# Gated linear recurrence followed by a top-two mixture-of-experts layer

A Trainium2 kernel in raw Bass, and a series of changes to it. Each change is traced through the code, then its result is given.

The kernel splits eight sequences into five chunks of 2, 4, 4, 4 and 2 groups, each group holding 512 tokens. For each group it normalises, projects, applies tanh gates and Gelu, runs a scan, adds the residual, normalises again and routes every token to two of eight experts. The gpsimd queue gathers routed tokens in blocks of 128 and later gathers the expert rows back for the combine step. The gpsimd queue walks the blocks in order, every other engine walks one common tick schedule in program order, and counting semaphores carry the order between engines and between dependent instructions of one engine. Small rings such as `xg`, `rows_out`, `state` and `value` are reused under those counts.

## The inputs

The reference program's inputs, by name, type and shape:

~~~text
L0_attn_x: float32 [8, 1024, 128]
L0_attn_w_norm: float32 [128]
L0_attn_W_in: float32 [128, 384]
L0_attn_lambda_log: float32 [128]
L0_attn_W_out: float32 [128, 128]
L0_ffn_w1: float32 [8, 512, 128]
L0_ffn_w2: float32 [8, 128, 256]
L0_ffn_router_w: float32 [8, 128]
~~~

## The kernel

This version passes the check below. Parts that the changes do not touch are left out, as marked.

~~~python
import concourse.bass as bass
from concourse import mybir
from contextlib import ExitStack
F32 = mybir.dt.float32
BF16 = mybir.dt.bfloat16
I32 = mybir.dt.int32
ALU = mybir.AluOpType
ACT = mybir.ActivationFunctionType
AX = mybir.AxisListType
P = 128
D = 128
E = 8
INTER = 256
SEQ = 1024
GROUP = 512
TPG = GROUP // P
SEQ_GROUPS = SEQ // GROUP
CHUNK_SEQS = (1, 2, 2, 2, 1)
CHUNKS = len(CHUNK_SEQS)
GROUPS = [SEQ_GROUPS * q for q in CHUNK_SEQS]
TILES = [TPG * g for g in GROUPS]
BLOCKS = [2 * t + E - 1 for t in TILES]
FIRST_GROUP = [sum(GROUPS[:c]) for c in range(CHUNKS + 1)]
FIRST_BLOCK = [sum(BLOCKS[:c]) for c in range(CHUNKS + 1)]
ALL_BLOCKS = FIRST_BLOCK[CHUNKS]
MAX_GROUPS, MAX_TILES, MAX_BLOCKS = max(GROUPS), max(TILES), max(BLOCKS)
ROWS_RING = 4
GATHER_RING = 8
W_STRIDE = 2 * INTER + 2 * D
W_TURNS = 12
RESULTS_AFTER = GATHER_RING + 4
HOTS = 4
HOT_RING = 8
RMS_EPS = 1e-6
LN_EPS = 1e-5
LOWEST = -3.0e38
RSQRT_MAGIC = float(0x5F3759DF)
def mixer_parts(c):
    groups, parts = GROUPS[c], []
    hot_ticks = 2 * TILES[c] // HOTS
    hots = -4 - hot_ticks
    parts += [(-3, "token_lists", 0), (-4, "block_experts", 0), (-5, "exps", 0)]
    parts += [(hots + q, "hots", q) for q in range(hot_ticks)]
    parts += [(hots + 1 + q, "hot_sums", q) for q in range(hot_ticks)]
    parts += [(hots - 4, "rank", 0), (hots - 2, "slots", 0), (hots - 1, "slots", 1)]
    parts += [(hots - 7, "pick", 0), (hots - 6, "pick", 1)]
    logits = hots - 7 - groups
    for g in range(groups):
        parts += [(logits - 3 + g, "x1", g), (logits - 1 + g, "turn_x1", g), (logits + g, "logits", g)]
    parts += [(logits - 5, "x1_stats", 0), (logits - 4, "x1_stats", 1)]
    recur = logits - 7 - 3 * groups
    for g in range(groups):
        at = recur + 3 * g
        parts += [(at, "recur", g), (at + 1, "scan", g), (at + 3, "mix", g), (at + 4, "residual", g)]
        if g % SEQ_GROUPS == 0:
            parts += [(at - 2, "gelu", g)]
        first = recur - 8 + 3 * g
        parts += [(first - 3, "normalise", g), (first - 1, "turn_x", g)]
        parts += [(first + k, "project", (g, k)) for k in range(3)]
    parts += [(recur - 13, "rms", 0), (recur - 12, "rms", 1)]
    parts += [(recur - 13 - groups + g, "squares", g) for g in range(groups)]
    return parts
def combine_parts(c):
    parts = [(9, "weights", 0)]
    for g in range(GROUPS[c]):
        at = 14 + 8 * g
        parts += [(at, "first", g), (at + 1, "second", g), (at + 2, "out_bn", g), (at + 6, "out", g)]
    parts = [p for p in parts if p[1] != "out"]
    parts += [(at + 3, "out_stats", 0), (at + 4, "out_stats", 1)]
    parts += [(at + 5 + g, "out", g) for g in range(GROUPS[c])]
    return parts
def schedule():
    ticks = {}
    for c in reversed(range(CHUNKS)):
        for t, name, arg in mixer_parts(c):
            ticks.setdefault(FIRST_BLOCK[c] + t, []).append((name, c, arg))
    free = 0
    for c in range(CHUNKS):
        parts = sorted(combine_parts(c), key=lambda part: part[0])
        base = max(FIRST_BLOCK[c + 1], free - parts[0][0])
        for t, name, arg in parts:
# ... lines 82 to 87 left out
FIRST_TICK, END_TICK, SCHEDULE = schedule()
BANK_T_USES = [part for t in range(FIRST_TICK, END_TICK) for part in SCHEDULE.get(t, ())
               if part[0] in ("turn_x", "turn_x1", "mix")]
TURNS = [part for part in BANK_T_USES if part[0] != "mix"]
def run_parts(tick, work):
    for name, c, arg in SCHEDULE.get(tick, ()):
        if name in work:
            work[name](c, arg)
def run_blocks(tick, lags):
    for lag, work in lags:
        n = tick - lag
        if 0 <= n < ALL_BLOCKS:
            c = max(c for c in range(CHUNKS) if FIRST_BLOCK[c] <= n)
            work(c, n - FIRST_BLOCK[c], n)
def moe_layer(nc, x, w_norm, w_in, lambda_log, w_out, w1, w2, router_w, out):
    x_rows = x.rearrange("b t d -> (b t) d")
    out_rows = out.rearrange("b t d -> (b t) d")
    def group_view(rows, g):
        r0 = g * GROUP
        return rows[r0:r0 + GROUP, :].rearrange("(p j) d -> p (j d)", j=TPG)
    x1_dram = [nc.dram_tensor(f"x1_rows_{c}", [GROUP * GROUPS[c], D], F32, kind="Internal").ap() for c in range(CHUNKS)]
    slot_dram = [nc.dram_tensor(f"slot_rows_{c}", [BLOCKS[c] * P, D], F32, kind="Internal").ap()
                 for c in range(CHUNKS)]
    with ExitStack() as ctx:
        def sb(name, shape, dt=F32):
            return ctx.enter_context(nc.sbuf_tensor(name, shape, dt))
        def bank(name):
            return ctx.enter_context(nc.psum_tensor(name, [P, 512], F32))
        def sem(name):
            return ctx.enter_context(nc.semaphore(name))
# ... lines 118 to 129 left out
        lane_iota = sb("lane_iota", [P, P])
        block_iota = sb("block_iota", [P, MAX_BLOCKS])
        token_f = sb("token_f", [P, MAX_TILES])
        first_key = sb("first_key", [P, MAX_TILES, E])
        block_no = sb("block_no", [P, MAX_BLOCKS, E])
        x_in = sb("x_in", [P, 2, MAX_TILES, D])
        square_junk = sb("square_junk", [P, MAX_TILES, D])
        sumsq = sb("sumsq", [P, MAX_TILES])
        rms_inv = sb("rms_inv", [P, MAX_TILES])
        nr_half, nr_tmp = ([sb(f"{name}_{k}", [P, MAX_TILES]) for k in range(3)] for name in ("nr_half", "nr_tmp"))
        nr_int = [sb(f"nr_int_{k}", [P, MAX_TILES], I32) for k in range(3)]
        x_norm = sb("x_norm", [P, 2, GROUP])
        x_norm_t = sb("x_norm_t", [P, 2, GROUP])
        tanh_a = sb("tanh_a", [P, MAX_GROUPS, GROUP])
        tanh_r = sb("tanh_r", [P, MAX_GROUPS, GROUP])
        value = sb("value", [P, SEQ_GROUPS, GROUP])
        gelu_v = sb("gelu_v", [P, SEQ_GROUPS, GROUP])
        gate_a = sb("gate_a", [P, GROUP])
        u1 = sb("u1", [P, GROUP])
        u2 = sb("u2", [P, GROUP])
        state = sb("state", [P, 2, GROUP])
        z = sb("z", [P, MAX_TILES, D])
        stats = sb("stats", [P, MAX_TILES, 6])
        mean = [sb(f"mean_{k}", [P, MAX_TILES]) for k in range(2)]
        mean_diff = [sb(f"mean_diff_{k}", [P, MAX_TILES]) for k in range(2)]
        var = [sb(f"var_{k}", [P, MAX_TILES]) for k in range(2)]
        rstd = sb("rstd", [P, MAX_TILES])
        neg_mean_rstd = sb("neg_mean_rstd", [P, MAX_TILES])
        x1 = [sb(f"x1_{k}", [P, MAX_TILES, D]) for k in range(3)]
        x1_t = sb("x1_t", [P, 2, GROUP])
        logits = sb("logits", [P, MAX_TILES, E])
        top1 = sb("top1", [P, MAX_TILES])
# ... lines 162 to 253 left out
        rank_read = sem("rank_read")
        rows_stored = [sem(f"rows_stored_{k}") for k in range(ROWS_RING)]
        og_ready = [sem(f"og_ready_{g}") for g in range(MAX_GROUPS)]
        s_done = sem("s_done")
        out_stats = sem("out_stats")
        fin_ready = sem("fin_ready")
        out_stored = [sem(f"out_stored_{c}") for c in range(CHUNKS)]
        dve_step = sem("dve_step")
        def fills(ring, k, blocks):
            return (blocks - k + ring - 1) // ring
        def og_fills(c, g):
            return 16 * 2 * TPG * sum(g < GROUPS[h] for h in range(c))
        def project_bank(c, k):
            return (ps_p, ps_h[0], ps_h[1])[k] if c == 0 else ps_p
        def w_bank(q):
            return (ps_y, ps_u)[q % 2]
        block = ctx.enter_context(nc.Block())
        @block.sync
        def _(sp):
            def load_x(c):
                if c >= 2:
                    sp.wait_ge(z_ready, FIRST_GROUP[c - 1])
                for g in range(GROUPS[c]):
                    sp.dma_start(x_in[:, c % 2, g * TPG:(g + 1) * TPG, :].rearrange("p j d -> p (j d)"),
                                 group_view(x_rows, FIRST_GROUP[c] + g)).then_inc(x_loaded[c], 16)
            def next_x(c, g):
                if g == GROUPS[c] - 1 and c + 2 < CHUNKS:
                    load_x(c + 2)
            def store_x1(c, g):
                sp.wait_ge(x1_ready, FIRST_GROUP[c] + g + 1)
                sp.dma_start(group_view(x1_dram[c], g),
                             x1[c % 3][:, g * TPG:(g + 1) * TPG, :].rearrange("p j d -> p (j d)")
                             ).then_inc(x1_stored[c], 16)
            def store_block(c, b, n):
                sp.wait_ge(rows_ready, n + 1)
                sp.dma_start(slot_dram[c][b * P:(b + 1) * P, :], rows_out[:, n % ROWS_RING, :]
                             ).then_inc(rows_stored[n % ROWS_RING], 16)
            def store_out(c, g):
                sp.wait_ge(fin_ready, FIRST_GROUP[c] + g + 1)
                sp.dma_start(group_view(out_rows, FIRST_GROUP[c] + g),
                             fin[:, g * TPG:(g + 1) * TPG, :].rearrange("p j d -> p (j d)")
                             ).then_inc(out_stored[c], 16)
            load_x(0)
            with nc.allow_non_contiguous_dma(reason="the router's 1024 weights, once"):
                sp.dma_start(router_t[:], router_w.rearrange("e d -> d e")).then_inc(w_ready, 16)
            sp.dma_start(w_in_raw[:], w_in).then_inc(w_ready, 16)
            sp.dma_start(w_norm_sb[:], w_norm.rearrange("(d o) -> d o", o=1)).then_inc(w_ready, 16)
            sp.dma_start(lam_log[:], lambda_log.rearrange("(d o) -> d o", o=1)).then_inc(w_ready, 16)
            sp.dma_start(w_out_raw[:], w_out).then_inc(w_ready, 16)
            load_x(1)
            sp.dma_start(w1_raw, w1.rearrange("e (k p) d -> p (e k) d", p=P)).then_inc(experts_in, 16)
            sp.dma_start(w2_raw[:].rearrange("p (e k) i -> p e (k i)", k=2), w2.rearrange("e p i -> p e i")
                         ).then_inc(experts_in, 16)
            for t in range(FIRST_TICK, END_TICK):
                run_blocks(t, ((3, store_block),))
                run_parts(t, {"residual": next_x, "x1": store_x1, "out": store_out})
            for c in range(CHUNKS):
                sp.wait_ge(out_stored[c], 16 * GROUPS[c])
        @block.gpsimd
        def _(gp):
            nc.gpsimd.memset(ident[:], 0.0).then_inc(consts_step, 1)
            nc.gpsimd.memset(before[:], 1.0).then_inc(consts_step, 1)
            gp.wait_ge(consts_step, 2)
            nc.gpsimd.affine_select(out=ident[:], in_=ident[:], compare_op=ALU.not_equal, fill=1.0, base=0,
                                    pattern=[[-1, P]], channel_multiplier=1).then_inc(consts_ready, 1)
            nc.gpsimd.affine_select(out=before[:], in_=before[:], compare_op=ALU.is_gt, fill=0.0, base=0,
                                    pattern=[[1, P]], channel_multiplier=-1).then_inc(consts_ready, 1)
            nc.gpsimd.memset(ones[:], 1.0).then_inc(consts_ready, 1)
            nc.gpsimd.memset(one_row[:], 1.0).then_inc(consts_ready, 1)
            for rows in picked.values():
                nc.gpsimd.memset(rows[:], 0.0).then_inc(consts_ready, 1)
            small = dict(allow_small_or_imprecise_dtypes=True)
            nc.gpsimd.iota(lane_iota[:], pattern=[[1, P]], base=0, channel_multiplier=0, **small).then_inc(consts_ready, 1)
            nc.gpsimd.iota(block_iota[:], pattern=[[1, MAX_BLOCKS]], base=0, channel_multiplier=0,
                           **small).then_inc(consts_ready, 1)
            nc.gpsimd.iota(token_f[:].rearrange("p (g j) -> p g j", j=TPG),
                           pattern=[[GROUP, MAX_GROUPS], [1, TPG]], base=0, channel_multiplier=TPG,
                           **small).then_inc(consts_ready, 1)
            nc.gpsimd.iota(first_key[:], pattern=[[0, MAX_TILES], [-1, E]], base=E, channel_multiplier=0,
                           **small).then_inc(consts_ready, 1)
            nc.gpsimd.iota(block_no[:], pattern=[[1, MAX_BLOCKS], [0, E]], base=0, channel_multiplier=0,
                           **small).then_inc(consts_ready, 1)
            def gather_block(c, b, n):
                if b == 0:
                    gp.wait_ge(x1_stored[c], 16 * GROUPS[c])
                    gp.wait_ge(tokens_known, c + 1)
                if n >= GATHER_RING:
                    gp.wait_ge(xg_turned, n - GATHER_RING + 1)
                gp.indirect_dma_start(xg[n % GATHER_RING][:], None, x1_dram[c],
                                      bass.IndirectOffsetOnAxis(ap=token_of[c % 2][:, b:b + 1], axis=0)
                                      ).then_inc(xg_ready[n % GATHER_RING], 16)
            def gather_result(c, m):
                k, i = m % 2, m // 2
                if m == 0:
                    for place in range(ROWS_RING):
                        gp.wait_ge(rows_stored[place], 16 * fills(ROWS_RING, place, FIRST_BLOCK[c + 1]))
                if c >= 1 and m % (2 * TPG) == 0:
                    gp.wait_ge(s_done, FIRST_GROUP[c - 1] + min(m // (2 * TPG) + 1, GROUPS[c - 1]))
                gp.indirect_dma_start(og[:, k, i, :], None, slot_dram[c],
                                      bass.IndirectOffsetOnAxis(ap=slot_i[c % 3][:, k, i:i + 1], axis=0)
                                      ).then_inc(og_ready[i // TPG], 16)
            results = [(c, m) for c in range(CHUNKS) for m in range(2 * TILES[c])]
            for c in range(CHUNKS):
                for b in range(BLOCKS[c]):
                    n = FIRST_BLOCK[c] + b
                    gather_block(c, b, n)
                    if results and n >= FIRST_BLOCK[results[0][0] + 1] + RESULTS_AFTER:
                        gather_result(*results.pop(0))
            for c, m in results:
                gather_result(c, m)
        PE = mybir.EngineType.PE
        CONSTS = 9 + len(picked)
        @block.tensor
        def _(pe):
            pe.wait_ge(consts_ready, CONSTS)
            pe.wait_ge(w_ready, 16 * 5)
            def free_bank_t(part):
                at = BANK_T_USES.index(part)
                if at and BANK_T_USES[at - 1][0] == "mix":
                    pe.wait_ge(z_ready, sum(use[0] == "mix" for use in BANK_T_USES[:at]))
                elif at:
                    pe.wait_ge(turn_copied, sum(use[0] != "mix" for use in BANK_T_USES[:at]))
            def turn_x(c, g):
                n = FIRST_GROUP[c] + g
                pe.wait_ge(xn_ready, n + 1)
                free_bank_t(("turn_x", c, g))
                t = ps_t[:].rearrange("p (q j) -> p j q", j=TPG)
                for j in range(TPG):
                    last = nc.tensor.transpose(t[:, j, :], x_norm[:, n % 2, j * D:(j + 1) * D], ident[:])
                last.then_inc(turned, 1)
            def project(c, g_k):
                g, k = g_k
                n = FIRST_GROUP[c] + g
                m = 3 * n + k
                if k == 0:
                    pe.wait_ge(turn_copied, TURNS.index(("turn_x", c, g)) + 1)
                if c >= 1:
                    pe.wait_ge(gates_ready, m)
                elif m >= 3:
                    pe.wait_ge(gates_ready, m - 2)
                nc.tensor.matmul(project_bank(c, k)[:], w_in_sb[:, k * D:(k + 1) * D], x_norm_t[:, n % 2, :],
                                 start=True, stop=True).then_inc(proj_ready, 1)
            def mix(c, g):
                n = FIRST_GROUP[c] + g
                pe.wait_ge(state_ready, n + 1)
                free_bank_t(("mix", c, g))
                st = state[:, n % 2, :].rearrange("p (q j) -> p j q", j=TPG)
                for j in range(TPG):
                    last = nc.tensor.matmul(ps_t[:, j * D:(j + 1) * D], st[:, j, :], w_out_sb[:],
                                            start=True, stop=True)
                last.then_inc(mixed, 1)
            def turn_x1(c, g):
                pe.wait_ge(x1_ready, FIRST_GROUP[c] + g + 1)
                free_bank_t(("turn_x1", c, g))
                for j in range(TPG):
                    last = nc.tensor.transpose(ps_t[:, j * P:(j + 1) * P], x1[c % 3][:, g * TPG + j, :], ident[:])
                last.then_inc(turned, 1)
            def logits_of(c, g):
                n = FIRST_GROUP[c] + g
                pe.wait_ge(turn_copied, TURNS.index(("turn_x1", c, g)) + 1)
                if c >= 1 and g == 0:
                    pe.wait_ge(tokens_known, c)
                for j in range(TPG):
                    last = nc.tensor.matmul(ps_logits[:, g * TPG + j, :], x1_t[:, n % 2, j * P:(j + 1) * P],
                                            router_t[:], start=True, stop=True)
                last.then_inc(logits_done, 1)
            def rank(c, _):
                tiles, picks = TILES[c], picked[TILES[c]]
                pe.wait_ge(logits_read, c + 1)
                pe.wait_ge(picked_ready, c + 1)
                nc.tensor.matmul(ps_rank[:, 0:tiles + 1, :], before[:], picks[:], start=True, stop=False)
                for i in range(tiles):
                    rest = tiles - i
                    last = nc.tensor.matmul(ps_rank[:, i + 1:tiles + 1, :], ones[:],
                                            picks[:, i:i + 1, :].to_broadcast([P, rest, E]),
                                            start=False, stop=(i == tiles - 1))
                last.then_inc(rank_ready, 1)
            def hot_sums(c, q):
                if q == 0:
                    pe.wait_ge(rank_read, c + 1)
                for m in range(q * HOTS, (q + 1) * HOTS):
                    n = 2 * FIRST_GROUP[c] * TPG + m
                    pe.wait_ge(hot_ready, n + 1)
                    nc.tensor.matmul(ps_token[:, 0:BLOCKS[c]], lane_hot[:, n % HOT_RING, :],
                                     block_hot[:, n % HOT_RING, 0:BLOCKS[c]],
                                     start=(m == 0), stop=(m == 2 * TILES[c] - 1)).then_inc(hot_used, 1)
            def turn_weights(_, q):
                if q == 0:
                    pe.wait_ge(experts_in, 32)
                if q >= 2:
                    pe.wait_ge(w_t_ready, q - 1)
                for j in range(4):
                    m = 4 * q + j
                    raw = w1_raw[:, m, :] if m < 4 * E else w2_raw[:, m - 4 * E, :]
                    last = nc.tensor.transpose(w_bank(q)[:, j * P:(j + 1) * P], raw, ident[:])
                last.then_inc(w_turned, 1)
# ... lines 450 to 461 left out
            def turn_rows(c, b, n):
                pe.wait_ge(xg_ready[n % GATHER_RING], 16 * (n // GATHER_RING + 1))
                if b == 0 and n >= 1:
                    pe.wait_ge(xg_t_ready, n)
                nc.tensor.transpose(ps_x[:, 0:P], xg[n % GATHER_RING][:], ident[:]).then_inc(xg_turned, 1)
            def down(c, b, n):
                pe.wait_ge(y_t_ready, n + 1)
                at = weights_at.pop(n)
                for j in range(2):
                    last = nc.tensor.matmul(ps_u[:, 0:D], y_t[:, n % 2, j * P:(j + 1) * P],
                                            w_t[:, bass.ds(at + (2 * INTER + j * D), D)],
                                            start=(j == 0), stop=(j == 1))
                last.then_inc(u_ready, 1)
            def turn_y(c, b, n):
                pe.wait_ge(y_ready, n + 1)
                for j in range(2):
                    last = nc.tensor.transpose(ps_y[:, j * P:(j + 1) * P], y[:, n % 2, j * P:(j + 1) * P], ident[:])
                last.then_inc(y_turned, 1)
# ... lines 480 to 485 left out
        def _(act):
            act.wait_ge(w_ready, 16 * 5)
            nc.scalar.activation(lam[:], lam_log[:], ACT.Sigmoid).then_inc(lam_ready, 1)
            def squares(c, g):
                act.wait_ge(x_loaded[c], 16 * GROUPS[c])
                if c >= 1 and g == 0:
                    act.wait_ge(xn_ready, FIRST_GROUP[c - 1] + 1)
                for i in range(g * TPG, (g + 1) * TPG):
                    last = nc.scalar.activation(square_junk[:, i, :], x_in[:, c % 2, i, :], ACT.Square,
                                                accum_out=sumsq[:, i:i + 1])
                last.then_inc(sumsq_ready, 1)
            def copy_xn(c, g):
                n = FIRST_GROUP[c] + g
                act.wait_ge(turned, TURNS.index(("turn_x", c, g)) + 1)
                if n >= 2:
                    act.wait_ge(proj_ready, 3 * (n - 1))
                nc.scalar.copy(x_norm_t[:, n % 2, :], ps_t[:]).then_inc(turn_copied, 1)
            def gates(c, g_k):
                g, k = g_k
                n = FIRST_GROUP[c] + g
                act.wait_ge(proj_ready, 3 * n + k + 1)
                if k < 2:
                    if n >= MAX_GROUPS:
                        act.wait_ge(state_ready, n - MAX_GROUPS + 1)
                    nc.scalar.activation((tanh_a, tanh_r)[k][:, n % MAX_GROUPS, :], project_bank(c, k)[:], ACT.Tanh,
                                         scale=0.5).then_inc(gates_ready, 1)
                else:
                    if n >= SEQ_GROUPS:
                        act.wait_ge(gelu_ready, n // SEQ_GROUPS)
                    nc.scalar.copy(value[:, n % SEQ_GROUPS, :], project_bank(c, k)[:]).then_inc(gates_ready, 1)
            def gelu(c, g):
                n = FIRST_GROUP[c] + g
                act.wait_ge(gates_ready, 3 * (n + SEQ_GROUPS))
                if n >= 1:
                    act.wait_ge(state_ready, n)
                nc.scalar.activation(gelu_v[:].rearrange("p a b -> p (a b)"),
                                     value[:].rearrange("p a b -> p (a b)"), ACT.Gelu).then_inc(gelu_ready, 1)
            def x1_of(c, g):
                act.wait_ge(x1_stats, c + 1)
                if c >= 3 and g == 0:
                    act.wait_ge(x1_stored[c - 3], 16 * GROUPS[c - 3])
                    act.wait_ge(s_done, FIRST_GROUP[c - 2])
                for i in range(g * TPG, (g + 1) * TPG):
                    last = nc.scalar.activation(x1[c % 3][:, i, :], z[:, i, :], ACT.Identity,
                                                bias=neg_mean_rstd[:, i:i + 1], scale=rstd[:, i:i + 1])
                last.then_inc(x1_ready, 1)
            def copy_x1(c, g):
                n = FIRST_GROUP[c] + g
                act.wait_ge(turned, TURNS.index(("turn_x1", c, g)) + 1)
                if n >= 2:
                    act.wait_ge(logits_done, n - 1)
                nc.scalar.copy(x1_t[:, n % 2, :], ps_t[:]).then_inc(turn_copied, 1)
            def exps(c, _):
                tiles = TILES[c]
                act.wait_ge(shifted_ready, c + 1)
                nc.scalar.activation(exp_logits[c % 3][:, 0:tiles, :], shifted[c % 2][:, 0:tiles, :], ACT.Exp)
                nc.scalar.activation(exp_gap[c % 3][:, 0:tiles], top_gap[c % 2][:, 0:tiles], ACT.Exp
                                     ).then_inc(exps_ready, 1)
            def copy_weights(_, q):
                w_v = w_t[:].rearrange("p (e n) -> p e n", n=W_STRIDE)
                act.wait_ge(w_turned, q + 1)
                if q < E:
                    nc.scalar.copy(w_v[:, q, 0:2 * INTER], w_bank(q)[:]).then_inc(w_t_ready, 1)
                else:
                    m = 2 * (q - E)
                    nc.scalar.copy(w_v[:, m:m + 2, 2 * INTER:W_STRIDE],
                                   w_bank(q)[:].rearrange("p (e k) -> p e k", e=2)).then_inc(w_t_ready, 1)
            def copy_rows(c, b, n):
                act.wait_ge(xg_turned, n + 1)
                nc.scalar.copy(xg_t[:, n % 2, :], ps_x[:, 0:P]).then_inc(xg_t_ready, 1)
            def gate(c, b, n):
                act.wait_ge(h_ready, n + 1)
                nc.scalar.activation(silu[:, n % 2, :], ps_h[n % 2][:, 0:INTER], ACT.Silu).then_inc(silu_ready, 1)
            def copy_y(c, b, n):
                act.wait_ge(y_turned, n + 1)
                nc.scalar.copy(y_t[:, n % 2, :], ps_y[:, 0:INTER]).then_inc(y_t_ready, 1)
            def copy_out(c, b, n):
                act.wait_ge(u_ready, n + 1)
                if n >= ROWS_RING:
                    act.wait_ge(rows_stored[n % ROWS_RING], 16 * (n // ROWS_RING))
                nc.scalar.copy(rows_out[:, n % ROWS_RING, :], ps_u[:, 0:D]).then_inc(rows_ready, 1)
            def out_of(c, g):
                act.wait_ge(out_stats, c + 1)
                if c >= 1 and g == 0:
                    act.wait_ge(out_stored[c - 1], 16 * GROUPS[c - 1])
                for i in range(g * TPG, (g + 1) * TPG):
                    last = nc.scalar.activation(fin[:, i, :], s[:, i, :], ACT.Identity,
                                                bias=out_shift[:, i:i + 1], scale=out_rstd[:, i:i + 1])
                last.then_inc(fin_ready, 1)
# ... lines 575 to 580 left out
        def _(dve):
            steps = [0]
            def mark(ins):
                ins.then_inc(dve_step, 1)
                steps[0] += 1
            def after_marks():
                dve.wait_ge(dve_step, steps[0])
            def link(ins):
                mark(ins)
                after_marks()
            def root_seed(k, dst, src, eps, scale):
                half, whole = nr_half[k][:, 0:dst.shape[1]], nr_int[k][:, 0:dst.shape[1]]
                link(nc.vector.tensor_scalar(half, src, scale, eps, ALU.mult, ALU.add))
                link(nc.vector.tensor_scalar(whole, half.bitcast(I32), 1, None, ALU.arith_shift_right))
                mark(nc.vector.tensor_scalar(dst.bitcast(I32), whole, -1.0, RSQRT_MAGIC, ALU.mult, ALU.add))
                mark(nc.vector.tensor_scalar(half, half, -0.5, None, ALU.mult))
            def root_steps(k, dst, count):
                half, tmp = nr_half[k][:, 0:dst.shape[1]], nr_tmp[k][:, 0:dst.shape[1]]
                after_marks()
                for _ in range(count):
                    link(nc.vector.tensor_tensor(tmp, dst, dst, ALU.mult))
                    link(nc.vector.tensor_tensor(tmp, tmp, half, ALU.mult))
                    link(nc.vector.scalar_tensor_tensor(dst, tmp, 1.5, dst, ALU.add, ALU.mult))
# ... lines 604 to 614 left out
            def deviations(k, rstd, shift):
                root_steps(k + 1, rstd, 3)
                return nc.vector.scalar_tensor_tensor(shift, mean[k][:, 0:rstd.shape[1]], -0.5, rstd,
                                                      ALU.mult, ALU.mult)
            def rms(c, half):
                inv = rms_inv[:, 0:TILES[c]]
                if half == 0:
                    dve.wait_ge(sumsq_ready, FIRST_GROUP[c + 1])
                    if c >= 1:
                        dve.wait_ge(xn_ready, FIRST_GROUP[c])
                    root_seed(0, inv, sumsq[:, 0:TILES[c]], RMS_EPS, 1.0 / D)
                else:
                    root_steps(0, inv, 3)
            def normalise(c, g):
                n = FIRST_GROUP[c] + g
                if n >= 2:
                    dve.wait_ge(turned, TURNS.index(turn_of_x[n - 2]) + 1)
                tiles = slice(g * TPG, (g + 1) * TPG)
                nc.vector.tensor_tensor(x_norm[:, n % 2, :].rearrange("p (j d) -> p j d", j=TPG),
                                        x_in[:, c % 2, tiles, :],
                                        rms_inv[:, tiles].rearrange("p (j o) -> p j o", o=1).to_broadcast([P, TPG, D]),
                                        ALU.mult).then_inc(xn_ready, 1)
            def recur(c, g):
                n = FIRST_GROUP[c] + g
                dve.wait_ge(gelu_ready, n // SEQ_GROUPS + 1)
                if n >= 1:
                    dve.wait_ge(state_ready, n)
                a = tanh_a[:, n % MAX_GROUPS, :]
                mark(nc.vector.tensor_scalar(gate_a[:], a, 0.5, 0.5, ALU.mult, ALU.add))
                mark(nc.vector.scalar_tensor_tensor(u1[:], a, -1.0, gelu_v[:, n % SEQ_GROUPS, :], ALU.add, ALU.mult))
            def scan(c, g):
                n = FIRST_GROUP[c] + g
                after_marks()
                link(nc.vector.scalar_tensor_tensor(u2[:], tanh_r[:, n % MAX_GROUPS, :], 1.0, u1[:],
                                                    ALU.add, ALU.mult))
                if n >= 2:
                    dve.wait_ge(mixed, n - 1)
                first = state[:, (n - 1) % 2, GROUP - 1:GROUP] if g % SEQ_GROUPS else 0.0
                nc.vector.tensor_tensor_scan(state[:, n % 2, :], gate_a[:], u2[:], first, ALU.mult, ALU.add
                                             ).then_inc(state_ready, 1)
            def residual(c, g):
                n = FIRST_GROUP[c] + g
                dve.wait_ge(mixed, n + 1)
                if c >= 1 and g == 0:
                    dve.wait_ge(x1_ready, FIRST_GROUP[c])
                tiles = slice(g * TPG, (g + 1) * TPG)
                nc.vector.scalar_tensor_tensor(z[:, tiles, :].rearrange("p j d -> p (j d)"),
                                               x_in[:, c % 2, tiles, :].rearrange("p j d -> p (j d)"), 2.0,
                                               ps_t[:], ALU.mult, ALU.add).then_inc(z_ready, 1)
                dve.wait_ge(z_ready, n + 1)
                for i in range(g * TPG, (g + 1) * TPG):
                    mark(nc.vector.bn_stats(stats[:, i, :], z[:, i, :]))
            def x1_statistics(c, half):
                tiles = TILES[c]
                if half == 0:
                    variances(0, stats, rstd[:, 0:tiles])
                else:
                    deviations(0, rstd[:, 0:tiles], neg_mean_rstd[:, 0:tiles]).then_inc(x1_stats, 1)
            def over_experts(v):
                return v.rearrange("p (i o) -> p i o", o=1).to_broadcast([P, v.shape[1], E])
            def pick_top(c, k, top):
                tiles = TILES[c]
                a, b, key = route_a[:, 0:tiles, :], route_b[:, 0:tiles], first_key[:, 0:tiles, :]
                link(nc.vector.tensor_reduce(top, logits[:, 0:tiles, :], AX.X, ALU.max))
                link(nc.vector.tensor_tensor(a, logits[:, 0:tiles, :], over_experts(top), ALU.is_equal))
                link(nc.vector.tensor_tensor(a, a, key, ALU.mult))
                link(nc.vector.tensor_reduce(b, a, AX.X, ALU.max))
                link(nc.vector.tensor_tensor(pick[:, k, 0:tiles, :], key, over_experts(b), ALU.is_equal))
            def pick_experts(c, k):
                tiles = TILES[c]
                values = logits[:, 0:tiles, :]
                if k == 0:
                    dve.wait_ge(logits_done, FIRST_GROUP[c + 1])
                    nc.vector.tensor_copy(values, ps_logits[:, 0:tiles, :]).then_inc(logits_read, 1)
                    dve.wait_ge(logits_read, c + 1)
                    pick_top(c, 0, top1[:, 0:tiles])
                    mark(nc.vector.tensor_tensor(shifted[c % 2][:, 0:tiles, :], values, over_experts(top1[:, 0:tiles]),
# ... lines 692 to 695 left out
                else:
                    pick_top(c, 1, top2[:, 0:tiles])
                    nc.vector.tensor_tensor(picked[tiles][:, 0:tiles, :], pick[:, 0, 0:tiles, :],
                                            pick[:, 1, 0:tiles, :], ALU.add).then_inc(picked_ready, 1)
                    nc.vector.tensor_tensor(top_gap[c % 2][:, 0:tiles], top2[:, 0:tiles], top1[:, 0:tiles],
                                            ALU.subtract).then_inc(shifted_ready, 1)
            def slots_of(c, half):
                tiles = TILES[c]
                base = route_a[:, 0:tiles, :]
                if half == 0:
                    dve.wait_ge(rank_ready, c + 1)
                    link(nc.vector.tensor_scalar(count_i[:], ps_rank[:, tiles, :], float(P - 1), None, ALU.add))
                    link(nc.vector.tensor_scalar(count_i[:], count_i[:], 7, None, ALU.arith_shift_right))
# ... lines 709 to 712 left out
                    nc.vector.tensor_tensor(base, ps_rank[:, 0:tiles, :],
                                            slot_base[:].rearrange("p (o e) -> p o e", o=1).to_broadcast([P, tiles, E]),
                                            ALU.add).then_inc(rank_read, 1)
                else:
                    dve.wait_ge(rank_read, c + 1)
                    for k in range(2):
                        mark(nc.vector.tensor_tensor(pick[:, k, 0:tiles, :], pick[:, k, 0:tiles, :], base, ALU.mult))
# ... lines 720 to 730 left out
            def hots(c, q):
                if q == 0:
                    after_marks()
                for m in range(q * HOTS, (q + 1) * HOTS):
                    k, i = m // TILES[c], m % TILES[c]
                    n = 2 * FIRST_GROUP[c] * TPG + m
                    if n >= HOT_RING:
                        dve.wait_ge(hot_used, n - HOT_RING + 1)
                    nc.vector.tensor_scalar(lane_hot[:, n % HOT_RING, :], lane_iota[:], slot_lane[:, k, i:i + 1], None,
                                            ALU.is_equal)
                    nc.vector.tensor_scalar(block_hot[:, n % HOT_RING, 0:BLOCKS[c]], block_iota[:, 0:BLOCKS[c]],
                                            slot_block[:, k, i:i + 1], token_f[:, i:i + 1],
                                            ALU.is_equal, ALU.mult).then_inc(hot_ready, 1)
            def block_experts(c, _):
                blocks = BLOCKS[c]
                link(nc.vector.tensor_tensor(ended[:, 0:blocks, :], block_no[:, 0:blocks, :],
                                             block_end[:].rearrange("p (o e) -> p o e", o=1)
                                             .to_broadcast([P, blocks, E]), ALU.is_ge))
                link(nc.vector.tensor_reduce(expert_f[:, 0:blocks], ended[:, 0:blocks, :], AX.X, ALU.add))
                link(nc.vector.tensor_scalar(expert_f[:, 0:blocks], expert_f[:, 0:blocks], float(E - 1), None, ALU.min))
                nc.vector.tensor_scalar(w_at[c % 2][:, 0:blocks], expert_f[:, 0:blocks], float(W_STRIDE), None,
                                        ALU.mult).then_inc(experts_known, 1)
            def token_lists(c, _):
                dve.wait_ge(hot_used, 2 * FIRST_GROUP[c + 1] * TPG)
                if c >= 2:
                    for place in range(GATHER_RING):
                        dve.wait_ge(xg_ready[place], 16 * fills(GATHER_RING, place, FIRST_BLOCK[c - 1]))
                nc.vector.tensor_copy(token_of[c % 2][:, 0:BLOCKS[c]], ps_token[:, 0:BLOCKS[c]]
                                      ).then_inc(tokens_known, 1)
            def product(c, b, n):
                dve.wait_ge(silu_ready, n + 1)
                nc.vector.tensor_tensor(y[:, n % 2, :], silu[:, n % 2, :], ps_h[n % 2][:, INTER:2 * INTER],
                                        ALU.mult).then_inc(y_ready, 1)
            def weights(c, _):
                tiles = TILES[c]
                dve.wait_ge(exps_ready, c + 1)
                link(nc.vector.tensor_reduce(exp_sum[:, 0:tiles], exp_logits[c % 3][:, 0:tiles, :], AX.X, ALU.add))
                link(nc.vector.reciprocal(weight[:, 0, 0:tiles], exp_sum[:, 0:tiles]))
                link(nc.vector.tensor_tensor(weight[:, 1, 0:tiles], weight[:, 0, 0:tiles], exp_gap[c % 3][:, 0:tiles],
                                             ALU.mult))
            def combine_first(c, g):
                dve.wait_ge(og_ready[g], og_fills(c + 1, g))
                if c >= 1 and g == 0:
                    dve.wait_ge(fin_ready, FIRST_GROUP[c])
                for i in range(g * TPG, (g + 1) * TPG):
                    mark(nc.vector.scalar_tensor_tensor(s[:, i, :], og[:, 0, i, :], weight[:, 0, i:i + 1],
                                                        x1[c % 3][:, i, :], ALU.mult, ALU.add))
            def combine_second(c, g):
                after_marks()
                for i in range(g * TPG, (g + 1) * TPG):
                    last = nc.vector.scalar_tensor_tensor(s[:, i, :], og[:, 1, i, :], weight[:, 1, i:i + 1],
                                                          s[:, i, :], ALU.mult, ALU.add)
                last.then_inc(s_done, 1)
            def out_bn_stats(c, g):
                dve.wait_ge(s_done, FIRST_GROUP[c] + g + 1)
                for i in range(g * TPG, (g + 1) * TPG):
                    mark(nc.vector.bn_stats(out_bn[:, i, :], s[:, i, :]))
            def out_statistics(c, half):
                tiles = TILES[c]
                if half == 0:
                    variances(1, out_bn, out_rstd[:, 0:tiles])
                else:
                    deviations(1, out_rstd[:, 0:tiles], out_shift[:, 0:tiles]).then_inc(out_stats, 1)
            turn_of_x = [part for part in TURNS if part[0] == "turn_x"]
            dve.wait_ge(w_ready, 16 * 5)
            dve.wait_ge(consts_ready, CONSTS)
            dve.wait_ge(lam_ready, 1)
            mark(nc.vector.tensor_scalar(w_in_sb[:], w_in_raw[:], w_norm_sb[:], None, ALU.mult))
            mark(nc.vector.tensor_scalar(w_out_sb[:], w_out_raw[:], lam[:], -0.25, ALU.mult, ALU.mult))
# ... lines 800 to 807 left out
_INS = ["L0_attn_x", "L0_attn_w_norm", "L0_attn_W_in", "L0_attn_lambda_log", "L0_attn_W_out",
        "L0_ffn_w1", "L0_ffn_w2", "L0_ffn_router_w"]
def kernel(**inputs):
# ... lines 811 to 816 left out
    for name in _INS:
        a = _np.ascontiguousarray(inputs[name])
        arrays[f"in_{name}"] = a
        args.append(nc.dram_tensor(f"in_{name}", a.shape, _mybir.dt.from_np(a.dtype), kind="ExternalInput").ap())
    out = nc.dram_tensor("out", (8, 1024, 128), _mybir.dt.from_np(_np.dtype("float32")), kind="ExternalOutput").ap()
# ... lines 822 to 825 left out
~~~

## The check

Each version is built for the chip and then run in the instruction-level simulator with its race detector on. The run must end, and the outputs must be finite and agree with the reference within bounds. A version can fail by a data race (a PSUM bank conflict among them), a semaphore race, a deadlock, NaN or inf, wrong values, a read of memory that it has not written, or a refusal by the build. The simulator fills memory that was never written with NaN and refuses most reads of bytes that still belong to an earlier tile.

## Change 1, to the kernel above

~~~diff
--- before.py
+++ after.py
@@ -49,6 +49,7 @@
         parts += [(logits - 3 + g, "x1", g), (logits - 1 + g, "turn_x1", g), (logits + g, "logits", g)]
     parts += [(logits - 5, "x1_stats", 0), (logits - 4, "x1_stats", 1)]
     recur = logits - 7 - 3 * groups
+    parts += [(recur - 2, "gelu", 0)]
     for g in range(groups):
         at = recur + 3 * g
         parts += [(at, "recur", g), (at + 1, "scan", g), (at + 3, "mix", g), (at + 4, "residual", g)]
~~~

The change adds a `gelu` part for group 0 at tick `recur - 2` of every chunk, beside the one that the loop over groups already emits for that group. Two things are to be checked: whether each `gelu_ready` count awaited in `recur` and `gates` still stands for the batch it needs, and whether every write of `gelu_v` is ordered against the reads in `recur`.

`mixer_parts` now lists `("gelu", 0)` twice at tick `recur - 2`, and each call ends in `.then_inc(gelu_ready, 1)`. Chunk 0 therefore raises the count to 2 for its single batch. `gates` at n = 2 asks for 1, which the first of the two calls supplies. `recur(1, 0)` has n = 2 and asks for `n // SEQ_GROUPS + 1` = 2, which chunk 0 alone supplies, so the batch of groups 2 and 3 is not covered. This fault first appears in chunk 1, after `state_ready` has reached 2.

The writes meet earlier. In chunk 0 both calls have n = 0: both wait for `gates_ready` at 6, both skip the `state_ready` wait, and both write all 1024 columns of `gelu_v`. No line on the scalar engine waits for `gelu_ready` between them, so the second write is not ordered after the first. `recur(0, 0)` waits for 1, so its read is unordered against the second write as well.

Both calls store the same values, so this double write alone would not harm a chip; the race detector still refuses it.

Verdict: it fails with a data race.

Result: the version failed with a data race.

~~~text
RaceCondition: Single-core race (core 0)
WRITE(gelu_v) without proper synchronization with prior op WRITE(gelu_v) which is Activation instruction #34, but this WRITE is only synchronized with Activation instructions through #33.
Prior Instruction I-7235 : ACT Activation wait:S[gates_ready]>=6 out=[dt.float32@gelu_v_set:[[1024, 128], [1, 1024]]] in=[dt.float32@value_set:[[1024, 128], [1, 1024]], 0, 1, 0] func=ActivationFunctionType.Gelu  update:S[gelu_ready]++1
Current Instruction I-7237 : ACT Activation wait:S[gates_ready]>=6 out=[dt.float32@gelu_v_set:[[1024, 128], [1, 1024]]] in=[dt.float32@value_set:[[1024, 128], [1, 1024]], 0, 1, 0] func=ActivationFunctionType.Gelu  update:S[gelu_ready]++1
~~~

## Change 2, to the kernel above

~~~diff
--- before.py
+++ after.py
@@ -23,6 +23,7 @@
 FIRST_GROUP = [sum(GROUPS[:c]) for c in range(CHUNKS + 1)]
 FIRST_BLOCK = [sum(BLOCKS[:c]) for c in range(CHUNKS + 1)]
 ALL_BLOCKS = FIRST_BLOCK[CHUNKS]
+GELU_GROUPS = [SEQ_GROUPS, SEQ_GROUPS] + [max(GROUPS)] * (CHUNKS - 2)
 MAX_GROUPS, MAX_TILES, MAX_BLOCKS = max(GROUPS), max(TILES), max(BLOCKS)
 ROWS_RING = 4
 GATHER_RING = 8
@@ -52,13 +53,15 @@
     for g in range(groups):
         at = recur + 3 * g
         parts += [(at, "recur", g), (at + 1, "scan", g), (at + 3, "mix", g), (at + 4, "residual", g)]
-        if g % SEQ_GROUPS == 0:
+        batch = g - g % GELU_GROUPS[c]
+        if g == batch:
             parts += [(at - 2, "gelu", g)]
-        first = recur - 8 + 3 * g
+        first = recur + 3 * batch - 2 + 3 * (g - min(batch + GELU_GROUPS[c], groups))
         parts += [(first - 3, "normalise", g), (first - 1, "turn_x", g)]
         parts += [(first + k, "project", (g, k)) for k in range(3)]
-    parts += [(recur - 13, "rms", 0), (recur - 12, "rms", 1)]
-    parts += [(recur - 13 - groups + g, "squares", g) for g in range(groups)]
+    rms = recur - 7 - 3 * min(groups, GELU_GROUPS[c])
+    parts += [(rms, "rms", 0), (rms + 1, "rms", 1)]
+    parts += [(rms - groups + g, "squares", g) for g in range(groups)]
     return parts
 def combine_parts(c):
     parts = [(9, "weights", 0)]
@@ -142,8 +145,7 @@
         x_norm_t = sb("x_norm_t", [P, 2, GROUP])
         tanh_a = sb("tanh_a", [P, MAX_GROUPS, GROUP])
         tanh_r = sb("tanh_r", [P, MAX_GROUPS, GROUP])
-        value = sb("value", [P, SEQ_GROUPS, GROUP])
-        gelu_v = sb("gelu_v", [P, SEQ_GROUPS, GROUP])
+        value = sb("value", [P, MAX_GROUPS, GROUP])
         gate_a = sb("gate_a", [P, GROUP])
         u1 = sb("u1", [P, GROUP])
         u2 = sb("u2", [P, GROUP])
@@ -355,10 +357,13 @@
             results = [(c, m) for c in range(CHUNKS) for m in range(2 * TILES[c])]
             for c in range(CHUNKS):
                 for b in range(BLOCKS[c]):
-                    n = FIRST_BLOCK[c] + b
-                    gather_block(c, b, n)
-                    if results and n >= FIRST_BLOCK[results[0][0] + 1] + RESULTS_AFTER:
-                        gather_result(*results.pop(0))
+                    gather_block(c, b, FIRST_BLOCK[c] + b)
+                    if c >= 1 and b >= RESULTS_AFTER:
+                        due = b - RESULTS_AFTER + 1
+                        if c < CHUNKS - 1:
+                            due = max(due, -(-2 * TILES[c - 1] * due // (BLOCKS[c] - RESULTS_AFTER)))
+                        while results[0][0] == c - 1 and results[0][1] < due:
+                            gather_result(*results.pop(0))
             for c, m in results:
                 gather_result(c, m)
         PE = mybir.EngineType.PE
@@ -510,16 +515,19 @@
                     nc.scalar.activation((tanh_a, tanh_r)[k][:, n % MAX_GROUPS, :], project_bank(c, k)[:], ACT.Tanh,
                                          scale=0.5).then_inc(gates_ready, 1)
                 else:
-                    if n >= SEQ_GROUPS:
-                        act.wait_ge(gelu_ready, n // SEQ_GROUPS)
-                    nc.scalar.copy(value[:, n % SEQ_GROUPS, :], project_bank(c, k)[:]).then_inc(gates_ready, 1)
+                    if n >= MAX_GROUPS:
+                        act.wait_ge(state_ready, n - MAX_GROUPS + 1)
+                    nc.scalar.copy(value[:, n % MAX_GROUPS, :], project_bank(c, k)[:]).then_inc(gates_ready, 1)
             def gelu(c, g):
                 n = FIRST_GROUP[c] + g
-                act.wait_ge(gates_ready, 3 * (n + SEQ_GROUPS))
-                if n >= 1:
-                    act.wait_ge(state_ready, n)
-                nc.scalar.activation(gelu_v[:].rearrange("p a b -> p (a b)"),
-                                     value[:].rearrange("p a b -> p (a b)"), ACT.Gelu).then_inc(gelu_ready, 1)
+                end = FIRST_GROUP[c] + min(g + GELU_GROUPS[c], GROUPS[c])
+                act.wait_ge(gates_ready, 3 * end)
+                while n < end:
+                    place = n % MAX_GROUPS
+                    count = min(end - n, MAX_GROUPS - place)
+                    v = value[:, place:place + count, :].rearrange("p a b -> p (a b)")
+                    nc.scalar.activation(v, v, ACT.Gelu).then_inc(gelu_ready, count)
+                    n += count
             def x1_of(c, g):
                 act.wait_ge(x1_stats, c + 1)
                 if c >= 3 and g == 0:
@@ -636,12 +644,12 @@
                                         ALU.mult).then_inc(xn_ready, 1)
             def recur(c, g):
                 n = FIRST_GROUP[c] + g
-                dve.wait_ge(gelu_ready, n // SEQ_GROUPS + 1)
+                dve.wait_ge(gelu_ready, n + 1)
                 if n >= 1:
                     dve.wait_ge(state_ready, n)
                 a = tanh_a[:, n % MAX_GROUPS, :]
                 mark(nc.vector.tensor_scalar(gate_a[:], a, 0.5, 0.5, ALU.mult, ALU.add))
-                mark(nc.vector.scalar_tensor_tensor(u1[:], a, -1.0, gelu_v[:, n % SEQ_GROUPS, :], ALU.add, ALU.mult))
+                mark(nc.vector.scalar_tensor_tensor(u1[:], a, -1.0, value[:, n % MAX_GROUPS, :], ALU.add, ALU.mult))
             def scan(c, g):
                 n = FIRST_GROUP[c] + g
                 after_marks()
~~~

The change applies Gelu in place in a `value` ring of `MAX_GROUPS`, in batches set by `GELU_GROUPS`, counts `gelu_ready` in groups, and paces result gathers within each chunk. Two things are to be checked: whether `state_ready` and `gelu_ready` order each `value` slot's copy, Gelu and read, and whether every wait in `gather_result` and `combine_first` can be met in the new issue order.

From n = 4, the copy into `value[:, n % MAX_GROUPS, :]` waits for `state_ready` at n - 3, the scan of group n - 4. That scan follows `after_marks()`, which covers group n - 4's marked `u1` read, so the slot is free. `gelu` waits for `gates_ready` at `3 * end`, three per group, so its copies are complete. The batches are groups 0–1, 2–3, 4–5, 6–9, 10–13 and 14–15. A batch of four fills slots 2, 3, 0, 1 through two disjoint activations of +2 each. The Trainium skill's TensorE page calls the scalar queue strict FIFO, so counts rise in group order and `n + 1` covers group n. Chunk 2's projections now start at tick 6 and chunk 3's at tick 45, after the preceding chunks' last scans at ticks -9 and 30, so the copies' waits can be met.

`due` is never below `b - RESULTS_AFTER + 1`, the one-per-block rate of the removed lines, so no result moves behind a later block, and the combine ticks are unchanged. For chunks 0 to 3, result 0's `rows_stored` waits still follow block 12 of the next chunk. A chunk's `s_done` waits need the preceding chunk's combine, whose gathers all stand earlier in `results`. No wait depends on gathers queued behind it.

Verdict: it passes the check.

Result: the version passed the check.

## Change 3, on top of change 2

This one passes the check and is taken as given; later changes start from it.

~~~diff
--- before.py
+++ after.py
@@ -66,7 +66,7 @@
 def combine_parts(c):
     parts = [(9, "weights", 0)]
     for g in range(GROUPS[c]):
-        at = 14 + 8 * g
+        at = 14 + 7 * g if c < CHUNKS - 2 else 16 + 9 * g
         parts += [(at, "first", g), (at + 1, "second", g), (at + 2, "out_bn", g), (at + 6, "out", g)]
     parts = [p for p in parts if p[1] != "out"]
     parts += [(at + 3, "out_stats", 0), (at + 4, "out_stats", 1)]
~~~

## Change 4, on top of change 3

~~~diff
--- before.py
+++ after.py
@@ -357,13 +357,10 @@
             results = [(c, m) for c in range(CHUNKS) for m in range(2 * TILES[c])]
             for c in range(CHUNKS):
                 for b in range(BLOCKS[c]):
-                    gather_block(c, b, FIRST_BLOCK[c] + b)
-                    if c >= 1 and b >= RESULTS_AFTER:
-                        due = b - RESULTS_AFTER + 1
-                        if c < CHUNKS - 1:
-                            due = max(due, -(-2 * TILES[c - 1] * due // (BLOCKS[c] - RESULTS_AFTER)))
-                        while results[0][0] == c - 1 and results[0][1] < due:
-                            gather_result(*results.pop(0))
+                    n = FIRST_BLOCK[c] + b
+                    gather_block(c, b, n)
+                    if results and n >= FIRST_BLOCK[results[0][0] + 1] + RESULTS_AFTER:
+                        gather_result(*results.pop(0))
             for c, m in results:
                 gather_result(c, m)
         PE = mybir.EngineType.PE
@@ -644,7 +641,7 @@
                                         ALU.mult).then_inc(xn_ready, 1)
             def recur(c, g):
                 n = FIRST_GROUP[c] + g
-                dve.wait_ge(gelu_ready, n + 1)
+                dve.wait_ge(gelu_ready, n // SEQ_GROUPS + 1)
                 if n >= 1:
                     dve.wait_ge(state_ready, n)
                 a = tanh_a[:, n % MAX_GROUPS, :]
~~~

The change restores one result gather per block after `RESULTS_AFTER`, across chunk boundaries, and makes `recur` wait for `n // SEQ_GROUPS + 1` on `gelu_ready`. Two things are to be checked: whether that count guarantees that Gelu has been applied to `value[:, n % MAX_GROUPS, :]`, and whether the `og_ready` waits in `combine_first` can be met before the vector engine signals the next chunk's `tokens_known`.

`gelu` raises `gelu_ready` by `count`, the number of groups it covered. Chunk 0's one activation works on slots 0 and 1 and adds 2. Groups 2 and 3 occupy slots 2 and 3, and their activation lifts the count to 4. `recur(1, 0)` has n = 2 and now waits for 2 // 2 + 1 = 2, which chunk 0 has already supplied. Its other wait, `state_ready` at 2, covers only the scans of groups 0 and 1. The `u1` instruction therefore reads `value[:, 2, :]` unordered against the in-place Gelu of that slot, and a chip could feed it the raw projection.

The gather order holds a second fault. Chunk 1's results follow blocks 74 to 105, so five of group 3's eight stand behind `gather_block` for block 101, which waits for `tokens_known` at 4. `token_lists(3, 0)` is at tick 98. With the combine base at `FIRST_BLOCK[2]` = 62, `combine_first(1, 3)` is at tick 97, where the vector engine and the gpsimd queue would block each other. The read in `recur(1, 0)`, at tick -19, is met first.

Verdict: it fails with a data race.

Result: the version failed with a data race.

~~~text
RaceCondition: Single-core race (core 0)
READ(value) without proper synchronization with prior op WRITE(value) which is Activation instruction #51, but this READ is only synchronized with Activation instructions through #42.
Prior Instruction I-7272 : ACT Activation out=[dt.float32@value_set+1024:[[2048, 128], [1, 1024]]] in=[dt.float32@value_set+1024:[[2048, 128], [1, 1024]], 0, 1, 0] func=ActivationFunctionType.Gelu  update:S[gelu_ready]+=2
[cut]
~~~
